# A change to a kernel

A Trainium2 kernel in Tile for eight cores. Each change is traced through the code before it is run; then its result is given, and at the end why.

## The inputs

From the reference program:

~~~python
kernel_name = 'mk_macaron_d1_jaxref_r8_86ccf9'
~~~

The reference program's inputs, by name, type and shape, before any split over the cores:

~~~text
L0_attn_hidden_states: bfloat16 [8, 256, 256]
L0_attn_Wq: bfloat16 [256, 256]
L0_attn_Wk: bfloat16 [256, 64]
L0_attn_Wv: bfloat16 [256, 64]
L0_attn_Wo: bfloat16 [256, 256]
L0_ffn_W_fc: bfloat16 [1024, 256]
L0_ffn_W_proj: bfloat16 [256, 1024]
~~~

## The kernel

This version passes the check below.

~~~python
import numpy as np
from contextlib import ExitStack
import ml_dtypes
from concourse import bass, mybir
from concourse.masks import make_identity
from concourse.replica_groups import PhysicalAddress, get_dma_mask_from_physical, logical_to_physical_core_id
BF = mybir.dt.bfloat16
F32 = mybir.dt.float32
ALU = mybir.AluOpType
ACTF = mybir.ActivationFunctionType
AX = mybir.AxisListType.X
ALL8 = ("core_a", "core_b", "hbm")
GROUPS = [list(range(8))]
EPS32 = float(np.finfo(np.float32).eps)
def input_shard_spec():
    return {
        "L0_attn_hidden_states": (ALL8, None, None),
        "L0_ffn_W_fc": (ALL8, None),
        "L0_ffn_W_proj": (None, ALL8),
    }
def rope_tables():
    freq = 1.0 / 10000.0 ** (np.arange(0, 8, 2, dtype=np.float32) / 8)
    ang = np.arange(256, dtype=np.float32)[None, :] * freq[:, None]
    cos, sin = np.cos(ang), np.sin(ang)
    tab = np.zeros((4, 32, 3, 256), np.float32)
    for e in range(8):
        c, s = cos[e // 2], sin[e // 2] * (1 if e % 2 else -1)
        tab[:, e, 0], tab[:, 16 + e, 0] = c, c
        tab[:, e, 1], tab[:, 16 + e, 1] = s, s
        tab[:, e, 2], tab[:, 16 + e, 2] = c, s
    tab[:, 8:16, 0] = 1.0
    tab[:, 8:16, 2] = 1.0
    return tab.reshape(128, 768).astype(ml_dtypes.bfloat16)
def kernel(tc, ins, outs):
    nc = tc.nc
    V, S, P, T = nc.vector, nc.scalar, nc.gpsimd, nc.tensor
    E = mybir.EngineType
    x_d, out = ins["L0_attn_hidden_states"], outs[0]
    table = nc.inline_tensor(rope_tables(), name="rope")
    with ExitStack() as es:
        one = es.enter_context(tc.sbuf_pool(name="one", bufs=1))
        psum = es.enter_context(tc.psum_pool(name="psum", bufs=2))
        def ps(tag, shape, dt=F32):
            return psum.tile(shape, dt, name=tag, tag=tag, bufs=dict(sc=4, mm=2, y=2)[tag])
        def sb(shape, dt, name):
            return one.tile(shape, dt, name=name)
        wfc = sb([128, 256], BF, "wfc")
        wpj = sb([128, 2, 128], BF, "wpj")
        x_in = sb([128, 2, 256], BF, "x_in")
        wq = sb([128, 2, 256], BF, "wq")
        wk = sb([128, 2, 64], BF, "wk")
        wv = sb([128, 2, 64], BF, "wv")
        wo = sb([128, 2, 256], BF, "wo")
        tab = sb([128, 3, 256], BF, "tab")
        cp = lambda ap: ap.rearrange("(c p) n -> p c n", p=128)
        nc.sync.dma_start(out=wfc[:], in_=ins["L0_ffn_W_fc"][:, :])
        nc.scalar.dma_start(out=wpj[:], in_=cp(ins["L0_ffn_W_proj"]))
        nc.sync.dma_start(out=x_in[:], in_=cp(x_d[0]))
        nc.sync.dma_start(out=wq[:], in_=cp(ins["L0_attn_Wq"]))
        nc.sync.dma_start(out=wk[:], in_=cp(ins["L0_attn_Wk"]))
        for c in range(2):
            nc.sync.dma_start(out=wo[:, c, :], in_=ins["L0_attn_Wo"].rearrange("(b c e) n -> c b e n", c=2, e=16)[c])
        nc.sync.dma_start(out=tab[:], in_=table[:, :].rearrange("p (k s) -> p k s", k=3))
        nc.sync.dma_start(out=wv[:], in_=cp(ins["L0_attn_Wv"]))
        es.enter_context(tc.manual_schedule(engines={E.PE, E.DVE, E.Activation, E.Pool}))
        S.preload_act_table_set("natural_log_exp_and_others")
        zero = sb([128, 512], BF, "zero")
        V.memset(zero[:], 0.0)
        cst = sb([128, 3], F32, "cst")
        V.memset(cst[:, 0:1], 4.0 * EPS32)
        V.memset(cst[:, 1:2], 1e-5)
        V.memset(cst[:, 2:3], -0.5)
        eps5 = cst[:, 1:2]
        def keep_warm(n):
            for _ in range(n):
                T.matmul(heat[:], lhsT=zero[:, 0:128], rhs=zero[:], start=True, stop=True)
        ident = sb([128, 128], BF, "ident")
        make_identity(nc, ident[:])
        ones = sb([128, 128], BF, "ones")
        mean1 = sb([128, 128], BF, "mean1")
        nsq = sb([128, 128], BF, "nsq")
        V.memset(ones[:], 1.0)
        V.memset(mean1[:], 1.0 / 256)
        V.memset(nsq[:], -1.0 / 128)
        wqx = sb([128, 2, 4, 4, 32], BF, "wqx")
        wkx = sb([128, 2, 2, 4, 32], BF, "wkx")
        wvc = sb([128, 2, 64], BF, "wvc")
        vaug = sb([128, 2, 4, 17], BF, "vaug")
        P.memset(wqx[:], 0.0)
        P.memset(wkx[:], 0.0)
        P.memset(vaug[:], 1.0)
        kz = sb([128, 4, 2, 128], BF, "kz")
        P.memset(kz[:], 0.0)
        ev1 = sb([128, 8, 2, 128], BF, "ev1")
        ev2 = sb([128, 8, 256], BF, "ev2")
        w1l = sb([128, 2, 128], BF, "w1l")
        w2l = sb([128, 256], BF, "w2l")
        def mm(shape, dt=F32):
            return ps("mm", shape, dt)
        def transpose2(dst, src, eng, w=128):
            tp = mm([128, 2, w], BF)
            for c in range(2):
                T.transpose(tp[:, c, :], src(c), ident[0:w, 0:w])
            (S.copy if eng is S else V.tensor_copy)(dst, tp[:])
        class Tern:
            def __init__(self, w3, name):
                self.w3 = w3
                self.sg, self.ab, self.sw, self.m = (sb([128, 64, 4], BF, f"{n}_{name}") for n in ("sg", "ab", "sw", "m"))
                self.q = sb([128, 256], BF, f"q_{name}")
                self.count = 64
                self.tot = sb([128, 4], F32, f"tot_{name}")
                self.sc = sb([128, 4], BF, f"sc_{name}")
                self.scb = self.sc[:].unsqueeze(1).to_broadcast([128, 64, 4])
            def act(self):
                S.activation(self.sg[:].rearrange("p e g -> p g e"), self.w3, ACTF.Sign)
                S.activation(self.ab[:].rearrange("p e g -> p g e"), self.w3, ACTF.Abs, scale=2.0)
            def total(self):
                V.tensor_reduce(self.tot[:], self.w3, axis=AX, op=ALU.add, apply_absolute_value=True)
            def act_sum(self):
                S.activation(self.sg[:].rearrange("p e g -> p g e"), self.w3, ACTF.Sign)
                for g in range(4):
                    S.activation(self.ab[:, :, g], self.w3[:, g, :], ACTF.Abs, scale=2.0, accum_out=self.tot[:, g:g + 1])
                self.count = 128
            def scale(self):
                V.tensor_scalar(self.sc[:], self.tot[:], 1.0 / self.count, 1e-8, op0=ALU.mult, op1=ALU.max)
            def signed(self):
                V.tensor_tensor(self.sw[:], self.sg[:], self.scb, op=ALU.mult)
            def mask(self):
                V.tensor_tensor(self.m[:], self.ab[:], self.scb, op=ALU.is_gt)
            def final(self, c):
                gs = slice(2 * c, 2 * c + 2)
                V.tensor_tensor(self.part(c).rearrange("p (g e) -> p e g", g=2), self.m[:, :, gs], self.sw[:, :, gs], op=ALU.mult)
            def part(self, c):
                return self.q[:, c * 128:(c + 1) * 128]
        fc = Tern(wfc[:].rearrange("p (g e) -> p g e", g=4), "fc")
        pj = Tern(wpj[:].rearrange("p c (g e) -> p (c g) e", g=2), "pj")
        xcT = sb([128, 2, 2, 128], BF, "xcT")
        xc = sb([128, 2, 256], BF, "xc")
        dg = sb([128, 2, 128], BF, "dg")
        class Ln1:
            def __init__(self, ck):
                self.ck = ck
                self.st, self.mv = sb([128, 6], F32, f"st_{ck}"), sb([128, 2], F32, f"mv_{ck}")
            def stats(self):
                V.bn_stats(self.st[:], x_in[:, self.ck, :])
            def aggr(self):
                V.bn_aggr(self.mv[:], self.st[:])
            def center(self):
                V.tensor_scalar(xc[:, self.ck, :], x_in[:, self.ck, :], self.mv[:, 0:1], None, op0=ALU.subtract)
            def floor(self):
                ve, c4 = sb([128, 1], F32, f"ve_{self.ck}"), sb([128, 1], F32, f"c4_{self.ck}")
                P.tensor_scalar(ve[:], self.mv[:, 1:2], 1e-5, None, op0=ALU.add)
                P.tensor_tensor(c4[:], ve[:], ve[:], op=ALU.mult)
                P.tensor_scalar(dg[:, self.ck, :], ident[:], c4[:], 1024 * EPS32, op0=ALU.mult, op1=ALU.mult)
            def transp(self, eng):
                transpose2(xcT[:, self.ck, :, :], lambda c: xc[:, self.ck, c * 128:(c + 1) * 128], eng)
        ln = [Ln1(0), Ln1(1)]
        cm = sb([128, 384], BF, "cm")
        def col_means():
            cps = mm([128, 384])
            for w_, o_, n_ in ((wq, 0, 256), (wk, 256, 64), (wv, 320, 64)):
                for c in range(2):
                    T.matmul(cps[:, o_:o_ + n_], lhsT=mean1[:], rhs=w_[:, c, :], start=c == 0, stop=c == 1)
            S.copy(cm[:], cps[:])
        cmq = cm[:, 0:256].rearrange("p (g j e) -> p j g e", g=4, j=4)
        cmk = cm[:, 256:320].rearrange("p (g e) -> p g e", g=4)
        def less(eng, dst, src, m):
            eng.tensor_tensor(dst, src, m, op=ALU.subtract)
        def prep_k():
            for c in range(2):
                srk = wk[:, c, :].rearrange("p (g e) -> p g e", g=4)
                dst = wkx[:, :, c, :, :]
                less(P, dst[:, 0, :, 0:16], srk, cmk)
                less(P, dst[:, 0, :, 16:24], srk[:, :, 0:8], cmk[:, :, 0:8])
                for par in range(2):
                    twice = lambda ap: ap[:, :, 1 - par:8:2].unsqueeze(2).to_broadcast([128, 4, 2, 4])
                    less(P, dst[:, 1, :, :].rearrange("p g (k e) -> p g k e", k=2)[:, :, :, par:8:2], twice(srk), twice(cmk))
        def prep_q(c):
            src = wq[:, c, :].rearrange("p (g j e) -> p j g e", g=4, j=4)
            less(V, wqx[:, c, :, :, 0:16], src, cmq)
            for par in range(2):
                less(P, wqx[:, c, :, :, 16 + par:24:2], src[:, :, :, 1 - par:8:2], cmq[:, :, :, 1 - par:8:2])
        def prep_v(c):
            less(V, wvc[:, c, :], wv[:, c, :], cm[:, 320:384])
        woc = sb([128, 2, 256], BF, "woc")
        wos = sb([128, 2], F32, "wos")
        def prep_o():
            V.tensor_reduce(wos[:], wo[:], axis=AX, op=ALU.add)
            V.tensor_scalar(wos[:], wos[:], 1.0 / 256, None, op0=ALU.mult)
            for c in range(2):
                V.tensor_scalar(woc[:, c, :], wo[:, c, :], wos[:, c:c + 1], None, op0=ALU.subtract)
        class Ffn:
            def __init__(self, xT, w, name):
                self.xT, self.w, self.name = xT, w, name
                self.r1, self.h, self.hh = (sb([128, 8, w], BF, f"{n}_{name}") for n in ("r1", "h", "hh"))
                self.z = {}
                self.vc = sb([w, 1], F32, f"ve_{name}"), sb([w, 1], F32, f"c4_{name}")
                self.lf = sb([w, 1], F32, f"fl_{name}"), sb([w, 1], F32, f"f_{name}")
                self.y = None
                self.x2q = sb([128, 2, w], BF, f"x2q_{name}")
            def cols(self, k):
                return slice(0, self.w) if k is None else slice(64 * k, 64 * k + 64)
            def rows(self, half):
                return slice(0, 8) if half is None else slice(4 * half, 4 * half + 4)
            def up(self, half, tag="mm", k=None):
                cs, rs = self.cols(k), self.rows(half)
                z = self.z[half, k] = ps(tag, [128, rs.stop - rs.start, cs.stop - cs.start])
                for r in range(rs.start, rs.stop):
                    for c in range(2):
                        T.matmul(z[:, r - rs.start, :], lhsT=ev1[:, r, c, :], rhs=self.xT[:, c, cs], start=c == 0, stop=c == 1)
            def relu(self, half, eng, k=None):
                dst, src = self.r1[:, self.rows(half), self.cols(k)], self.z[half, k][:]
                if eng is S:
                    S.activation(dst, src, ACTF.Relu)
                else:
                    V.tensor_scalar(dst, src, 0.0, None, op0=ALU.max)
            def times_self(self, eng, dst, src, half, k):
                at = (slice(None), self.rows(half), self.cols(k))
                if eng is S:
                    S.activation(dst[at], src[at], ACTF.Square)
                else:
                    eng.tensor_tensor(dst[at], src[at], src[at], op=ALU.mult)
            def square(self, half, eng=None, k=None):
                self.times_self(eng or V, self.h, self.r1, half, k)
            def square2(self, half, eng=None, k=None):
                self.times_self(eng or V, self.hh, self.h, half, k)
            def down_t(self, half):
                if half == 0:
                    self.y = ps("y", [128, 2, self.w])
                    T.matmul(self.y[:], lhsT=zero[:, 0:128], rhs=zero[:, 0:2 * self.w], start=True, stop=False)
                for r in range(4 * half, 4 * half + 4):
                    for d in range(2):
                        T.matmul(self.y[:, d, :], lhsT=ev2[:, r, d * 128:(d + 1) * 128], rhs=self.h[:, r, :],
                                 start=False, stop=r == 7 and d == 1)
            def power_t(self, half, ck):
                if half == 0:
                    self.ms = ps("sc", [128, self.w])
                    T.matmul(self.ms[:], lhsT=ones[:], rhs=dg[:, ck, :], start=True, stop=False)
                for r in range(4 * half, 4 * half + 4):
                    T.matmul(self.ms[:], lhsT=ones[:], rhs=self.hh[:, r, :], start=False, stop=r == 7)
            def squares(self, k=None, eng=P):
                cs = self.cols(k)
                eng.tensor_tensor(self.x2q[:, :, cs], self.xT[:, :, cs], self.xT[:, :, cs], op=ALU.mult)
            def variance(self):
                self.vg = ps("sc", [self.w, 2])
                for c in range(2):
                    T.matmul(self.vg[:, 1:2], lhsT=self.x2q[:, c, :], rhs=mean1[:, 0:1], start=c == 0, stop=c == 1)
            def power(self, half):
                for r in range(4 * half, 4 * half + 4):
                    T.matmul(self.vg[:, 0:1], lhsT=self.hh[:, r, :], rhs=ones[:, 0:1], start=r == 0, stop=r == 7)
            def down(self, half, tag="y"):
                if self.y is None:
                    self.y = ps(tag, [self.w, 256])
                for r in range(4 * half, 4 * half + 4):
                    T.matmul(self.y[:], lhsT=self.h[:, r, :], rhs=ev2[:, r, :], start=r == 0, stop=r == 7)
            def floor(self):
                ve, self.c4 = self.vc
                V.tensor_scalar(ve[:], self.vg[:, 1:2], 1e-5, None, op0=ALU.add)
                V.scalar_tensor_tensor(self.c4[:], ve[:], 4.0 * EPS32, ve[:], op0=ALU.mult, op1=ALU.mult)
            def factor(self):
                l, self.f = self.lf
                S.activation(l[:], self.vg[:, 0:1], ACTF.Ln, scale=4.0 / 1024, bias=self.c4[:])
                S.activation(self.f[:], l[:], ACTF.Exp, scale=-0.5)
            def add(self, dst, res):
                V.scalar_tensor_tensor(dst, self.y[:], self.f[:], res, op0=ALU.mult, op1=ALU.add)
        u1 = sb([128, 2, 2, 128], BF, "u1")
        x1T = sb([128, 2, 2, 128], BF, "x1T")
        xnT = sb([128, 2, 2, 128], BF, "xnT")
        x1c = sb([128, 2, 2, 128], BF, "x1c")
        qsb = sb([128, 4, 256], BF, "qsb")
        f1 = [Ffn(xcT[:, ck, :, :], 128, f"1{ck}") for ck in range(2)]
        rows = {}
        def row_ln(key, src, **kw):
            l = rows[key] = sb([128, 128], F32, f"rl_{key}")
            S.activation(l[:], src, ACTF.Ln, **kw)
        def row_exp(key):
            f = sb([128, 128], F32, f"rf_{key}")
            S.activation(f[:], rows[key][:], ACTF.Exp, scale=-0.5)
            rows[key] = f[:].unsqueeze(1).to_broadcast([128, 2, 128])
        def f_ln(ck):
            row_ln(f"f{ck}", f1[ck].ms[:], scale=4.0 / 1024)
        def f_exp(ck):
            row_exp(f"f{ck}")
        def half_ffn(ck):
            V.tensor_tensor(u1[:, ck, :, :], f1[ck].y[:], rows[f"f{ck}"], op=ALU.mult)
        def residual(ck):
            V.tensor_tensor(x1T[:, ck, :, :], u1[:, ck, :, :], xcT[:, ck, :, :], op=ALU.add)
        sq, m2 = (sb([128, 2, 2, 128], BF, "sq"), sb([128, 2, 128], BF, "m2"))
        mps, e2 = [None, None], [None, None]
        def mean(ck, tag):
            mps[ck] = ps(tag, [128, 128])
            for c in range(2):
                T.matmul(mps[ck][:], lhsT=mean1[:], rhs=u1[:, ck, c, :], start=c == 0, stop=c == 1)
        def sq_x(ck, eng):
            if eng is S:
                S.activation(sq[:, ck, :, :], x1T[:, ck, :, :], ACTF.Square)
            else:
                V.tensor_tensor(sq[:, ck, :, :], x1T[:, ck, :, :], x1T[:, ck, :, :], op=ALU.mult)
        def sq_mean(ck):
            S.activation(m2[:, ck, :], mps[ck][:], ACTF.Square)
        def var(ck, tag):
            e2[ck] = ps(tag, [128, 128])
            for c in range(2):
                T.matmul(e2[ck][:], lhsT=mean1[:], rhs=sq[:, ck, c, :], start=c == 0, stop=False)
            T.matmul(e2[ck][:], lhsT=nsq[:], rhs=m2[:, ck, :], start=False, stop=True)
        def n_ln(ck):
            row_ln(f"n{ck}", e2[ck][:], bias=eps5)
        def n_exp(ck):
            row_exp(f"n{ck}")
        def center_x(ck):
            V.tensor_tensor(x1c[:, ck, :, :], x1T[:, ck, :, :], mps[ck][:].unsqueeze(1).to_broadcast([128, 2, 128]), op=ALU.subtract)
        def norm_x(ck):
            P.tensor_tensor(xnT[:, ck, :, :], x1T[:, ck, :, :], rows[f"n{ck}"], op=ALU.mult)
        tabn = sb([128, 2, 3, 128], F32, "tabn")
        def table_k(ck):
            V.tensor_tensor(tabn[:, ck, 0:2, :], tab[:, 0:2, ck * 128:(ck + 1) * 128], rows[f"n{ck}"], op=ALU.mult)
        def table_q(ck):
            P.tensor_tensor(tabn[:, ck, 2, :], tab[:, 2, ck * 128:(ck + 1) * 128], rows[f"n{ck}"][:, 0, :], op=ALU.mult)
        x1t = sb([128, 2, 256], BF, "x1t")
        def residual_t(ck):
            xt = ps("y", [128, 256])
            T.matmul(xt[:], lhsT=ident[:], rhs=x_in[:, ck, :], start=True, stop=False)
            for c in range(2):
                T.matmul(xt[:, c * 128:(c + 1) * 128], lhsT=u1[:, ck, c, :], rhs=ident[:], start=False, stop=c == 1)
            S.copy(x1t[:, ck, :], xt[:])
        kps, qps, vps = [None, None], [None, None], [None, None]
        def proj_k(ck, tag):
            kps[ck] = ps(tag, [128, 2, 128])
            for ab in range(2):
                for c in range(2):
                    T.matmul(kps[ck][:, ab, :], lhsT=wkx[:, ab, c, :, :], rhs=x1T[:, ck, c, :], start=c == 0, stop=c == 1)
        def proj_q(ck, n, *tags):
            qps[ck] = []
            for j0 in range(0, 4, n):
                t = ps(tags[j0 // n], [128, n, 128])
                for j in range(n):
                    for c in range(2):
                        T.matmul(t[:, j, :], lhsT=wqx[:, c, j0 + j, :, :], rhs=x1T[:, ck, c, :], start=c == 0, stop=c == 1)
                qps[ck].append(t)
        def proj_v(ck, tag, eng):
            vps[ck] = ps(tag, [128, 64])
            for c in range(2):
                T.matmul(vps[ck][:], lhsT=xnT[:, ck, c, :], rhs=wvc[:, c, :], start=c == 0, stop=c == 1)
            (S.copy if eng is S else V.tensor_copy)(vaug[:, ck, :, 0:16], vps[ck][:].rearrange("p (g e) -> p g e", g=4))
        ktmp = sb([128, 2, 2, 128], BF, "ktmp")
        def rope_k(ck):
            V.tensor_tensor(ktmp[:, ck, :, :], kps[ck][:], tabn[:, ck, 0:2, :], op=ALU.mult)
        def add_k(ck, g, eng):
            row = slice(32 * g, 32 * g + 32)
            eng.tensor_tensor(kz[row, g, ck, :], ktmp[row, ck, 0, :], ktmp[row, ck, 1, :], op=ALU.add)
        def rope_q(ck, a=0, b=128):
            V.tensor_tensor(qsb[:, :, ck * 128 + a:ck * 128 + b], qps[ck][0][:, :, a:b], tabn[:, ck, 2:3, a:b].to_broadcast([128, 4, b - a]), op=ALU.mult)
        CH = [(64 * i, 64) for i in range(4)]
        pt = [sb([128, 2, 4, 4, w], BF, f"pt_{i}") for i, (_, w) in enumerate(CH)]
        def score(i, gs, ts):
            s0, w = CH[i]
            g, m, t0, n = gs.start, gs.stop - gs.start, ts.start, ts.stop - ts.start
            t = ps("sc", [128, n, m, 4, w])
            for b in range(m):
                for k in range(n):
                    T.matmul(t[:, k, b, :, :], lhsT=kz[:, g + b, t0 + k, :], rhs=qsb[:, :, s0:s0 + w], start=True, stop=True)
            S.activation(pt[i][:, ts, gs, :, :], t[:], ACTF.Exp, scale=0.25)
        o = [None] * 4
        every = [sb([128, 8, 256], BF, "every_0")] + [sb([64, 8, 256], BF, f"every_{i}") for i in (1, 2)]
        onT2, x2T2, x2, fin = ([sb(shape, dt, f"{n}_{f}") for f in range(2)] for n, shape, dt in (
            ("onT", [128, 2, 128], BF), ("x2T", [128, 2, 128], BF), ("x2", [128, 256], F32), ("fin", [128, 256], BF)))
        half_of = lambda t, i: t[s0_f(i)][:, :, CH[i][0] % 128:CH[i][0] % 128 + CH[i][1]]
        s0_f = lambda i: CH[i][0] // 128
        onT, x2T = [half_of(onT2, i) for i in range(4)], [half_of(x2T2, i) for i in range(4)]
        blank = sb([128, 512], BF, "blank")
        f2 = [Ffn(x2T2[f][:], 128, f"2{f}") for f in range(2)]
        def pv(i):
            o[i] = ps("y", [128, 8, 17])
            for g in range(4):
                for b in range(2):
                    for tch in range(2):
                        T.matmul(o[i][:, 2 * g + b, :], lhsT=pt[i][:, tch, g, 2 * b:2 * b + 2, :].rearrange("p c s -> p (c s)"), rhs=vaug[:, tch, g, :], start=tch == 0, stop=tch == 1)
        def inv_o(i):
            rec = sb([128, CH[i][1] // 8], F32, f"rec_{i}")
            V.reciprocal(rec[:], o[i][:, :, 16])
            return rec
        def norm_o(i, rec):
            n = CH[i][1] // 8
            on = sb([128, n, 16], BF, f"on_{i}")
            V.tensor_tensor(on[:], o[i][:, :, 0:16], rec[:].unsqueeze(2).to_broadcast([128, n, 16]), op=ALU.mult)
            return on[:].rearrange("p h e -> p (h e)")
        def turn_o(i, onf):
            tp = mm([128, 128], BF)
            T.transpose(tp[:], onf, ident[:])
            V.tensor_copy(onT[i], tp[:].rearrange("p (c s) -> p c s", c=2))
        def proj_t(i):
            s0, w = CH[i]
            xp = mm([128, 2, w])
            for d in range(2):
                for c in range(2):
                    T.matmul(xp[:, d, :], lhsT=woc[:, c, d * 128:(d + 1) * 128], rhs=onT[i][:, c, :], start=c == 0, stop=c == 1)
            V.tensor_tensor(x2T[i], xp[:], x1c[:, s0 // 128, :, s0 % 128:s0 % 128 + w], op=ALU.add)
        def proj(f, tag="y", eng=S):
            y2 = ps(tag, [128, 256])
            T.matmul(y2[:], lhsT=ident[:], rhs=x1t[:, f, :], start=True, stop=False)
            for c in range(2):
                T.matmul(y2[:], lhsT=onT2[f][:, c, :], rhs=wo[:, c, :], start=False, stop=c == 1)
            return lambda: (S.copy if eng is S else V.tensor_copy)(x2[f][:], y2[:])
        good = sb([128, 2, 32], BF, "good")
        NF = 16
        bad, mine, seen, flag = sb([NF, 64], BF, "bad"), sb([NF, 32], BF, "mine"), sb([NF, 8, 32], BF, "seen"), sb([1, 1], F32, "flag")
        V.memset(mine[:], 0.0)
        def inside(i, rec):
            n = CH[i][1] // 8
            cs = slice(n * i, n * i + n)
            P.tensor_scalar(good[:, 0, cs], rec[:], 1e-25, None, op0=ALU.is_gt)
            P.tensor_scalar(good[:, 1, cs], rec[:], 1e25, None, op0=ALU.is_lt)
        def count():
            tot = ps("mm", [NF, 64])
            T.matmul(tot[:], lhsT=ones[:, 0:NF], rhs=good[:].rearrange("p a n -> p (a n)"), start=True, stop=True)
            return tot
        def raise_flag(tot):
            V.tensor_scalar(bad[:], tot[:], 127.5, None, op0=ALU.is_lt, op1=ALU.add, accum_out=mine[:, 0:1])
        def any_flag():
            V.tensor_reduce(flag[:], seen[0:1, :, :], axis=mybir.AxisListType.XY, op=ALU.add)
        def load_flag():
            return nc.values_load(flag[:].bitcast(mybir.dt.int32), engines=[E.PE, E.DVE, E.Activation, E.Pool, E.SP], min_val=0, max_val=2 ** 31 - 1,
                                  skip_runtime_bounds_check_because="a count, as the bits of a float that is not negative")
        def exact():
            with tc.For_i(0, 4, 1) as g:
                one_g = bass.ds(g, 1)
                oes = ps("y", [128, 2, 4, 17])
                for ck in range(2):
                    for b in range(2):
                        sc = ps("sc", [128, 2, 256])
                        for c in range(2):
                            T.matmul(sc[:, c, :], lhsT=qsb[:, 2 * b + c, ck * 128:(ck + 1) * 128], rhs=kz[:, one_g, :, :].rearrange("p g t s -> p (g t s)"), start=True, stop=True)
                        top, pe, pT = ex_m[b], ex_p[b], ex_t[b]
                        V.tensor_reduce(top[:], sc[:], axis=AX, op=ALU.max)
                        V.tensor_scalar(top[:], top[:], -0.25, None, op0=ALU.mult)
                        tp = mm([128, 2, 2, 128], BF)
                        for c in range(2):
                            S.activation(pe[:, c, :], sc[:, c, :], ACTF.Exp, scale=0.25, bias=top[:, c:c + 1])
                            for t in range(2):
                                T.transpose(tp[:, c, t, :], pe[:, c, t * 128:(t + 1) * 128], ident[:])
                        V.tensor_copy(pT[:], tp[:])
                        for c in range(2):
                            for t in range(2):
                                T.matmul(oes[:, ck, 2 * c + b, :], lhsT=pT[:, c, t, :], rhs=vaug[:, t, one_g, :].rearrange("p g e -> p (g e)"), start=t == 0, stop=t == 1)
                    V.reciprocal(ex_r[:], oes[:, ck, :, 16])
                    V.tensor_tensor(ex_o[:, ck, :, one_g, :, :].rearrange("p c g b e -> p c (g b) e"), oes[:, ck, :, 0:16].rearrange("p (c b) e -> p c b e", c=2),
                                    ex_r[:].rearrange("p (c b) -> p c b", c=2).unsqueeze(3).to_broadcast([128, 2, 2, 16]), op=ALU.mult)
            for ck in range(2):
                transpose2(onT2[ck][:], lambda c: ex_o[:, ck, c, :, :, :].rearrange("p g b e -> p (g b e)"), V)
        ex_m, ex_r = [sb([128, 2], F32, f"ex_m{b}") for b in range(2)], sb([128, 4], F32, "ex_r")
        ex_o = sb([128, 2, 2, 4, 2, 16], BF, "ex_o")
        ex_p = [sb([128, 2, 256], BF, f"ex_p{b}") for b in range(2)]
        ex_t = [sb([128, 2, 2, 128], BF, f"ex_t{b}") for b in range(2)]
        with tc.collective(replica_groups=GROUPS, shared_outs=[ev1[:], ev2[:]], sems=2) as cc:
            a, b = cc.sems
            heat = ps("y", [128, 512])
            keep_warm(7)
            fc.act()
            fc.total()
            fc.scale()
            fc.signed()
            fc.mask()
            for c in range(2):
                fc.final(c)
            pj.act_sum()
            for c in range(2):
                tp = mm([128, 128], BF)
                T.transpose(tp[:], fc.part(c), ident[:])
                (S.copy, V.tensor_copy)[c](w1l[:, c, :], tp[:])
                if c == 0:
                    ln[0].stats()
            n1 = cc.remote_dma_broadcast_einops(ev1[:], w1l[:], remote_sem=a, repeat="R p c f -> S p R c f")
            pj.scale()
            ln[0].aggr()
            pj.signed()
            pj.mask()
            ln[0].center()
            for c in range(2):
                pj.final(c)
            keep_warm(2)
            col_means()
            ln[0].transp(S)
            ln[1].stats()
            transpose2(w2l[:].rearrange("p (c d) -> p c d", c=2), pj.part, S)
            ln[1].aggr()
            ln[1].center()
            n2 = cc.remote_dma_broadcast_einops(ev2[:], w2l[:], remote_sem=b, repeat="R p f -> S p R f")
            ln[0].floor()
            ln[1].transp(S)
            ln[1].floor()
            cc.wait_inc(a, n1, acquire=[ev1[:]])
            cc.wait_inc(b, n2, acquire=[ev2[:]])
        prep_k()
        for c in range(2):
            prep_q(c)
            prep_v(c)
        prep_o()
        for ck in range(2):
            for half in range(2):
                f1[ck].up(half, "sc")
        for ck in range(2):
            for half in range(2):
                f1[ck].relu(half, S)
        f1[0].square(0)
        f1[0].square(1)
        f1[0].square2(0)
        f1[0].square2(1)
        f1[0].down_t(0)
        f1[0].down_t(1)
        f1[0].power_t(0, 0)
        f1[0].power_t(1, 0)
        f_ln(0)
        f_exp(0)
        f1[1].square(0)
        f1[1].square(1)
        f1[1].square2(0)
        f1[1].square2(1)
        f1[1].down_t(0)
        f1[1].down_t(1)
        half_ffn(0)
        residual(0)
        sq_x(0, V)
        mean(0, "mm")
        sq_mean(0)
        f1[1].power_t(0, 1)
        f1[1].power_t(1, 1)
        f_ln(1)
        var(0, "mm")
        proj_k(0, "sc")
        proj_q(0, 4, "sc")
        center_x(0)
        n_ln(0)
        f_exp(1)
        n_exp(0)
        residual_t(0)
        half_ffn(1)
        residual(1)
        table_k(0)
        table_q(0)
        mean(1, "mm")
        sq_x(1, S)
        sq_mean(1)
        rope_k(0)
        residual_t(1)
        rope_q(0, 0, 64)
        var(1, "mm")
        add_k(0, 0, V)
        add_k(0, 1, V)
        add_k(0, 2, P)
        add_k(0, 3, P)
        norm_x(0)
        proj_k(1, "y")
        n_ln(1)
        n_exp(1)
        rope_q(0, 64, 128)
        table_k(1)
        rope_k(1)
        add_k(1, 0, V)
        add_k(1, 1, V)
        add_k(1, 2, P)
        add_k(1, 3, P)
        table_q(1)
        low, high, both = slice(0, 2), slice(2, 4), slice(0, 2)
        one_g = [slice(g, g + 1) for g in range(4)]
        recs, onf = [None] * 4, [None] * 4
        def finish(i):
            recs[i] = inv_o(i)
            onf[i] = norm_o(i, recs[i])
        for i in range(2):
            for gs in (low, high):
                score(i, gs, slice(0, 1))
        proj_q(1, 4, "y")
        rope_q(1)
        center_x(1)
        norm_x(1)
        proj_v(0, "mm", V)
        for gs in (low, high):
            score(0, gs, slice(1, 2))
        proj_v(1, "mm", V)
        for gs in (low, high):
            score(1, gs, slice(1, 2))
        score(2, one_g[0], both)
        V.memset(blank[:], 0.0)
        for e in every:
            n = e.shape[0]
            nc.sync.dma_start(out=e[:].rearrange("p (a b) f -> p a (b f)", b=2), in_=blank[0:n, :].unsqueeze(1).to_broadcast([n, 4, 512]))
        pv(0)
        finish(0)
        inside(0, recs[0])
        score(2, one_g[1], both)
        score(2, one_g[2], both)
        pv(1)
        recs[1] = inv_o(1)
        turn_o(0, onf[0])
        onf[1] = norm_o(1, recs[1])
        inside(1, recs[1])
        score(2, one_g[3], both)
        score(3, one_g[0], both)
        proj_t(0)
        f2[0].squares(0)
        turn_o(1, onf[1])
        score(3, one_g[1], both)
        proj_t(1)
        f2[0].squares(1)
        score(3, one_g[2], both)
        f2[0].up(None, "sc", 0)
        f2[0].relu(None, V, 0)
        score(3, one_g[3], both)
        pv(2)
        finish(2)
        f2[0].square(None, V, 0)
        f2[0].up(None, "sc", 1)
        f2[0].relu(None, S, 1)
        pv(3)
        recs[3] = inv_o(3)
        turn_o(2, onf[2])
        f2[0].square2(None, S, 0)
        evac0 = proj(0, "sc")
        onf[3] = norm_o(3, recs[3])
        inside(2, recs[2])
        inside(3, recs[3])
        f2[0].square(None, V, 1)
        proj_t(2)
        f2[1].squares(0)
        turn_o(3, onf[3])
        evac0()
        f2[0].variance()
        pieces = [(0, 0, 128), (1, 0, 64), (1, 64, 64)]
        def send(cc, i):
            f, p0, n = pieces[i]
            return cc.remote_dma_broadcast_einops(every[i][:], fin[f][p0:p0 + n, :], remote_sem=cc.sems[i], repeat="R p f -> S p R f")
        def route(arm, rank):
            first = arm.logical - arm.logical % 8
            phys = lambda r: logical_to_physical_core_id(first + r, arm.node_id_4, trn_type="TRN2")
            return PhysicalAddress.from_phys(phys(0)), get_dma_mask_from_physical(phys(rank), phys(0))
        def store(i):
            f, p0, n = pieces[i]
            nc.sync.dma_start(out=out[:, f * 128 + p0:f * 128 + p0 + n, :].rearrange("r p d -> p r d"), in_=every[i][:])
        with tc.collective(replica_groups=GROUPS, shared_outs=[e[:] for e in every] + [seen[:]], sems=4) as cc:
            f2[0].down(0)
            f2[0].floor()
            f2[0].square2(None, V, 1)
            proj_t(3)
            f2[1].squares(1)
            f2[1].up(None, "sc", 0)
            f2[1].relu(None, S, 0)
            tot = count()
            raise_flag(tot)
            nf = cc.remote_dma_broadcast_einops(seen[:], mine[:], remote_sem=cc.sems[3], repeat="R p f -> S p R f")
            f2[1].up(0, "sc", 1)
            f2[1].relu(0, S, 1)
            f2[1].up(1, "sc", 1)
            f2[1].relu(1, S, 1)
            f2[0].power(0)
            f2[0].power(1)
            f2[0].factor()
            f2[1].square(None, V, 0)
            f2[0].down(1)
            f2[1].square(0, V, 1)
            f2[1].square(1, V, 1)
            f2[1].square2(None, V, 0)
            f2[0].add(fin[0][:], x2[0][:])
            f2[1].variance()
            evac1 = proj(1, "mm")
            f2[1].square2(0, S, 1)
            f2[1].square2(1, S, 1)
            evac1()
            f2[1].floor()
            f2[1].down(0, "sc")
            f2[1].power(0)
            f2[1].power(1)
            f2[1].factor()
            f2[1].down(1)
            f2[1].add(fin[1][:], x2[1][:])
            for arm in tc.SwitchCoreId([E.Pool], n=256):
                rank = arm.logical % 8
                to, mask = route(arm, rank)
                for i, (f, p0, n) in enumerate(pieces):
                    cc.remote_dma(every[i][:, rank, :], fin[f][p0:p0 + n, :], remote_sem=cc.sems[i], pid=to.pnc, routing_id=to.rid, dma_engine_mask=mask)
                if rank == 0:
                    for i in range(3):
                        cc.wait_inc(cc.sems[i], sum(route(arm, r)[1].bit_count() for r in range(8)), acquire=[every[i][:]])
            cc.wait_inc(cc.sems[3], nf, acquire=[seen[:]])
        for i in range(3):
            store(i)
        any_flag()
        redo = load_flag()
        with tc.If(redo > 0):
            exact()
            for i in range(4):
                proj_t(i)
            for f in range(2):
                g = f2[f]
                g.y = None
                g.squares(None, V)
                for half in range(2):
                    g.up(half, "sc")
                    g.relu(half, S)
                    g.square(half)
                    g.square2(half)
                    g.down(half)
                g.variance()
                for half in range(2):
                    g.power(half)
                g.floor()
                g.factor()
                proj(f)()
                g.add(fin[f][:], x2[f][:])
            with tc.collective(replica_groups=GROUPS, shared_outs=[e[:] for e in every], sems=3) as cc:
                ns = [send(cc, i) for i in range(3)]
                for i in range(3):
                    cc.wait_inc(cc.sems[i], ns[i], acquire=[every[i][:]])
            for i in range(3):
                store(i)
~~~

## The check

Each version is built for the chip and then run in the instruction-level simulator with its race detector on. The run must end, and the outputs must be finite and agree with the reference within bounds. A version can fail by a data race, a semaphore race, a deadlock, NaN or inf, wrong values, a read of memory that it has not written, or a refusal by the build. The simulator fills memory that was never written with NaN and refuses most reads of bytes that still belong to an earlier tile. Tile gives a tile its slot at its first write; tiles of one tag take their slots in the order in which the code first writes them, while other ready work may be reordered; a deadlock over slots is found when the kernel is built.

## Change 1, to the kernel above

~~~diff
--- before.py
+++ after.py
@@ -311,11 +311,9 @@
             V.tensor_tensor(x1c[:, ck, :, :], x1T[:, ck, :, :], mps[ck][:].unsqueeze(1).to_broadcast([128, 2, 128]), op=ALU.subtract)
         def norm_x(ck):
             P.tensor_tensor(xnT[:, ck, :, :], x1T[:, ck, :, :], rows[f"n{ck}"], op=ALU.mult)
-        tabn = sb([128, 2, 3, 128], F32, "tabn")
-        def table_k(ck):
-            V.tensor_tensor(tabn[:, ck, 0:2, :], tab[:, 0:2, ck * 128:(ck + 1) * 128], rows[f"n{ck}"], op=ALU.mult)
-        def table_q(ck):
-            P.tensor_tensor(tabn[:, ck, 2, :], tab[:, 2, ck * 128:(ck + 1) * 128], rows[f"n{ck}"][:, 0, :], op=ALU.mult)
+        tabn = sb([128, 2, 1, 128], F32, "tabn")
+        def table_q(ck, eng):
+            eng.tensor_tensor(tabn[:, ck, 0, :], tab[:, 2, ck * 128:(ck + 1) * 128], rows[f"n{ck}"][:, 0, :], op=ALU.mult)
         x1t = sb([128, 2, 256], BF, "x1t")
         def residual_t(ck):
             xt = ps("y", [128, 256])
@@ -342,14 +340,15 @@
             for c in range(2):
                 T.matmul(vps[ck][:], lhsT=xnT[:, ck, c, :], rhs=wvc[:, c, :], start=c == 0, stop=c == 1)
             (S.copy if eng is S else V.tensor_copy)(vaug[:, ck, :, 0:16], vps[ck][:].rearrange("p (g e) -> p g e", g=4))
-        ktmp = sb([128, 2, 2, 128], BF, "ktmp")
+        ktmp, ksum = sb([128, 2, 2, 128], F32, "ktmp"), sb([128, 2, 128], F32, "ksum")
         def rope_k(ck):
-            V.tensor_tensor(ktmp[:, ck, :, :], kps[ck][:], tabn[:, ck, 0:2, :], op=ALU.mult)
-        def add_k(ck, g, eng):
+            V.tensor_tensor(ktmp[:, ck, :, :], kps[ck][:], tab[:, 0:2, ck * 128:(ck + 1) * 128], op=ALU.mult)
+            V.tensor_tensor(ksum[:, ck, :], ktmp[:, ck, 0, :], ktmp[:, ck, 1, :], op=ALU.add)
+        def norm_k(ck, g, eng):
             row = slice(32 * g, 32 * g + 32)
-            eng.tensor_tensor(kz[row, g, ck, :], ktmp[row, ck, 0, :], ktmp[row, ck, 1, :], op=ALU.add)
+            eng.tensor_tensor(kz[row, g, ck, :], ksum[row, ck, :], rows[f"n{ck}"][row, 0, :], op=ALU.mult)
         def rope_q(ck, a=0, b=128):
-            V.tensor_tensor(qsb[:, :, ck * 128 + a:ck * 128 + b], qps[ck][0][:, :, a:b], tabn[:, ck, 2:3, a:b].to_broadcast([128, 4, b - a]), op=ALU.mult)
+            V.tensor_tensor(qsb[:, :, ck * 128 + a:ck * 128 + b], qps[ck][0][:, :, a:b], tabn[:, ck, :, a:b].to_broadcast([128, 4, b - a]), op=ALU.mult)
         CH = [(64 * i, 64) for i in range(4)]
         pt = [sb([128, 2, 4, 4, w], BF, f"pt_{i}") for i, (_, w) in enumerate(CH)]
         def score(i, gs, ts):
@@ -528,38 +527,35 @@
         var(0, "mm")
         proj_k(0, "sc")
         proj_q(0, 4, "sc")
-        center_x(0)
+        rope_k(0)
         n_ln(0)
         f_exp(1)
         n_exp(0)
         residual_t(0)
         half_ffn(1)
+        table_q(0, V)
+        norm_k(0, 2, P)
+        norm_k(0, 3, P)
+        norm_k(0, 0, V)
+        norm_k(0, 1, V)
+        rope_q(0, 0, 64)
         residual(1)
-        table_k(0)
-        table_q(0)
         mean(1, "mm")
         sq_x(1, S)
         sq_mean(1)
-        rope_k(0)
         residual_t(1)
-        rope_q(0, 0, 64)
+        rope_q(0, 64, 128)
+        proj_k(1, "y")
+        norm_x(0)
         var(1, "mm")
-        add_k(0, 0, V)
-        add_k(0, 1, V)
-        add_k(0, 2, P)
-        add_k(0, 3, P)
-        norm_x(0)
-        proj_k(1, "y")
+        rope_k(1)
         n_ln(1)
         n_exp(1)
-        rope_q(0, 64, 128)
-        table_k(1)
-        rope_k(1)
-        add_k(1, 0, V)
-        add_k(1, 1, V)
-        add_k(1, 2, P)
-        add_k(1, 3, P)
-        table_q(1)
+        norm_k(1, 0, V)
+        norm_k(1, 1, V)
+        norm_k(1, 2, P)
+        norm_k(1, 3, P)
+        table_q(1, P)
         low, high, both = slice(0, 2), slice(2, 4), slice(0, 2)
         one_g = [slice(g, g + 1) for g in range(4)]
         recs, onf = [None] * 4, [None] * 4
@@ -571,6 +567,7 @@
                 score(i, gs, slice(0, 1))
         proj_q(1, 4, "y")
         rope_q(1)
+        center_x(0)
         center_x(1)
         norm_x(1)
         proj_v(0, "mm", V)
~~~

### Trace

1. The diff, in order.
   - `tabn` shrinks to `[128, 2, 1, 128]` F32. `table_k` goes. `table_q` takes an engine and writes index 0.
   - `ktmp` becomes F32 and `ksum` `[128, 2, 128]` F32 is new. `rope_k` multiplies `kps` by the raw `tab` and adds the two planes into `ksum`. `norm_k` replaces `add_k` and multiplies a 32-row slice of `ksum` by `rows["n.."]` into `kz`. `rope_q` reads `tabn[:, ck, :, a:b]`.
   - In the schedule, `rope_k(0)` moves up to where `center_x(0)` stood. `table_q(0, V)`, the four `norm_k(0, ..)` calls and `rope_q(0, 0, 64)` come before `residual(1)`. `rope_q(0, 64, 128)`, `proj_k(1, "y")`, `norm_x(0)`, `var(1, "mm")`, `rope_k(1)`, `n_ln(1)`, `n_exp(1)` and `norm_k(1, ..)` follow.
   - `center_x(0)` moves down to just before `center_x(1)`, after `rope_q(1)`. It reads the PSUM tile `mps[0]`, tag "mm".

2. Shapes and values. Formerly kz = kps0·(cos·n) + kps1·(sin·n); now it is (kps0·cos + kps1·sin)·n. The factor n varies along the free dimension, the token, so the two are equal. `tabn[:, ck, :, a:b]` has shape [128, 1, b-a] and broadcasts to [128, 4, b-a], as `tabn[:, ck, 2:3, a:b]` did. `rows["n0"][row, 0, :]` is [32, 128], matching `ksum[row, ck, :]` and `kz[row, g, ck, :]`. The algebra holds.

3. Operand legality. `rope_k` has one PSUM input, `kps`, and one SBUF input, `tab`, on VectorE; the Trainium skill's PSUM page allows at most one PSUM tensor input for such an instruction. `norm_k` on Pool reads only `ksum` and the row factor, both SBUF. Both inputs of each `norm_k` start at partition 32g, the same quadrant. The F32 change in `ktmp` and the new `ksum` add 2 KiB per partition, and `tabn` gives back 2 KiB, so space is essentially unchanged.

4. Are new reads written first? `ksum[:, 0]` is written by `rope_k(0)`, before any `norm_k(0, ..)`. `rows["n0"]` becomes the broadcast AP in `n_exp(0)`, which precedes `table_q(0, V)` and `norm_k(0, ..)`. For chunk 1, `rope_k(1)` and `n_exp(1)` precede `norm_k(1, ..)`. The off-diagonal rows of `kz` still come from `P.memset(kz[:], 0.0)`. No gap.

5. Tags "sc" and "y". `proj_k(0, "sc")` and `proj_q(0, 4, "sc")` are released by `rope_k(0)` and `rope_q(0, 64, 128)`, both before the first `score`. For "y" (2 slots): `residual_t(0)` takes the slot freed by `half_ffn(0)`; `residual_t(1)` takes that of `f1[1].y`, freed by `half_ffn(1)`; `proj_k(1, "y")` takes the slot of `xt` 0 after its `S.copy`; `proj_q(1, 4, "y")` takes the slot of `xt` 1. Every release is earlier on its engine than anything that needs it. Closed.

6. Tag "mm" has two slots: `bufs=dict(sc=4, mm=2, y=2)[tag]`. The order of first writes here is `mean(0)`, `var(0)`, `mean(1)`, `var(1)`, `proj_v(0)`, `proj_v(1)`. Before the change:
   - `mps[0]` takes slot A. Its readers are `sq_mean(0)` and `center_x(0)`, the latter at the front of the section.
   - `e2[0]` takes slot B, and `n_ln(0)` is its last reader.
   - `mps[1]` and `e2[1]` then take A and B in some order, because both earlier tiles are finished with.

7. The same by hand after the change.
   - `mps[0]` in slot A now has its last reader, `center_x(0)`, after `rope_q(1)`.
   - `e2[0]` in slot B is freed by `n_ln(0)`.
   - `mean(1, "mm")`: slot A is still held, so `mps[1]` takes B. Its readers are `sq_mean(1)` and `center_x(1)`, the latter also late.
   - `var(1, "mm")`: `e2[1]` needs a third tile. A waits for `center_x(0)` and B for `center_x(1)`. A tile is released after all its accessors, so `e2[1]` cannot be written until one of those two has run.

8. Can `center_x(0)` run before `var(1)`? Its data are ready: `x1T[0]` comes from `residual(0)` and `mps[0]` from `mean(0)`. By data alone it could go early. The kernel, however, has entered `tc.manual_schedule(engines={E.PE, E.DVE, E.Activation, E.Pool})`, which names DVE, so the DVE stream should follow the written order. In that order these DVE instructions precede `center_x(0)`: `rope_k(1)`, `norm_k(1, 0, V)`, `norm_k(1, 1, V)` and `rope_q(1)`. The Trainium skill's PSUM page also states that the VectorE queue is strict FIFO, so a waiting instruction there is not passed.

9. Following the chain. `norm_k(1, 0, V)` reads `rows["n1"]`, produced by `n_exp(1)` from `n_ln(1)`, which reads `e2[1][:]`. `e2[1]` is written by `var(1)` on PE, which waits for a "mm" slot. That slot is released by `center_x(0)` or `center_x(1)`, both behind `norm_k(1, 0, V)` on DVE. The cycle is: `var(1)` → slot → `center_x(0)` → DVE order → `norm_k(1, 0, V)` → `n_exp(1)` → `n_ln(1)` → `var(1)`. `rope_q(1)` closes a second one, since it reads `tabn` from `table_q(1, P)`, which also needs `rows["n1"]`.

10. Could another slot break it? Earlier "mm" tiles (`cps`, the transposes) are done and give no third slot. `e2[1]` cannot share a slot with `mps[1]`, because `center_x(1)` is even later. In the passing order `center_x(0)` stood before all of this, so only `mps[1]` was held while `var(1)` ran.

11. Remaining places. `norm_x(0)` on Pool needs only `x1T[0]` and `rows["n0"]`, and `proj_v(0)` comes after it. The tail of the kernel is untouched, and the collectives are not affected.

12. Weighing. The arithmetic, operands and fresh reads all close. The moved `center_x(0)` leaves both "mm" slots held while `var(1)` asks for one, and the DVE order puts the release behind a consumer of `var(1)`. Given the manual order on DVE this holds on every schedule. The forecast is a deadlock over slots, found when the kernel is built; only a scheduler free to lift `center_x(0)` ahead on DVE would escape it.

Verdict before the run: it deadlocks (chance of passing: 5 in 100).

### Result

The version deadlocked.

~~~text
concourse.bass_interp.DeadlockException: Deadlock detected!
Tile mm_517 (needed by I-518, InstMatmult from kernel.py::304) is waiting for a slot of tag 'mm' (without tag= or offset=, a tile's tag is its name) of pool 'psum' (bufs=2); all of that tag's slots are held by mm_445, mm_500.
If the tiles on a line above must be live at the same time, raise bufs= for their tag or give some of them another tag.
Core 0, ins I-519, InstMatmult from kernel.py::304 deadlocked waiting for instruction I-518, InstMatmult from kernel.py::304 to start in instruction I-519
Core 0, ins I-520, InstMatmult from kernel.py::305 deadlocked waiting for instruction I-519, InstMatmult from kernel.py::304 to start in instruction I-520
Core 0, ins I-524, InstActivation from kernel.py::275 deadlocked waiting for instruction I-520, InstMatmult from kernel.py::305 to complete in instruction I-524
Core 0, ins I-526, InstActivation from kernel.py::278 deadlocked waiting for instruction I-524, InstActivation from kernel.py::275 to complete in instruction I-526
Core 0, ins I-527, InstTensorTensor from kernel.py::349 deadlocked waiting for instruction I-526, InstActivation from kernel.py::278 to complete in instruction I-527
Core 0, ins I-528, InstTensorTensor from kernel.py::349 deadlocked waiting for instruction I-526, InstActivation from kernel.py::278 to complete in instruction I-528
Core 0, ins I-528, InstTensorTensor from kernel.py::349 deadlocked waiting for instruction I-527, InstTensorTensor from kernel.py::349 to start in instruction I-528
Core 0, ins I-530, InstTensorTensor from kernel.py::349 deadlocked waiting for instruc
~~~

## Trying a fix

Step 9 of the trace found this fault: `mm_517` is `e2[1]`, whose first matmul is I-518 in `var(1, "mm")`. `mm_445` and `mm_500` are `mps[0]` and `mps[1]`. I-527 and I-528 are `norm_k(1, 0, V)` and `norm_k(1, 1, V)`, ahead of the late `center_x(0)`.

~~~diff
--- before.py
+++ after.py
@@ -548,4 +548,5 @@
         proj_k(1, "y")
         norm_x(0)
+        center_x(0)
         var(1, "mm")
         rope_k(1)
@@ -568,5 +569,4 @@
         proj_q(1, 4, "y")
         rope_q(1)
-        center_x(0)
         center_x(1)
         norm_x(1)
~~~

`center_x(0)` needs only `x1T[0]` and `mps[0]`, and now precedes `var(1, "mm")`, so one "mm" slot is released without any result of `var(1)`. `mps[1]` keeps the other until `center_x(1)`, which precedes `proj_v(1, "mm", V)`; `proj_v(0)` can take the slot of `e2[1]` after `n_ln(1)`. No tile or byte is added. The remaining risk is a fault in the new K path that the deadlock hid, and its operands and "sc" and "y" slots recount cleanly. Chance of passing: 93 in 100.

The patched version passed the check.

The run confirms that moving `center_x(0)` breaks the cycle and that the new K path passes the check; the patched version was not run on a chip. Both hunks make one move, so the patch cures the fault. It gives up the late place of `center_x(0)`, which now stands before `rope_k(1)` on VectorE, and keeps the rest of the change. Just before `rope_k(0)`, where the call stood before the change, is another place the code allows.

## Why change 1 failed

A slot must be freed by an instruction that does not depend on the tile waiting for it. Here `mm=2` in the code and the message's wait for a slot show it broken. Before the change, `center_x(0)` stood ahead of `mean(1, "mm")`, so `mps[0]` was released without any result of `var(1, "mm")`. `center_x(1)` may stay late, because then only `mps[1]` is held.

On a chip. The build stops while the instructions are being ordered, so no program exists and nothing reaches a chip.

The trace in hindsight. The forecast of a deadlock was right. Steps 7 to 9 decided it. Step 8 rested partly on a reading of `tc.manual_schedule`, whose behaviour is not printed; "I-527 ... to start in instruction I-528" supports that order, though `center_x(0)` itself does not appear in the printed part. Step 3's space count holds: 1 KiB for `ktmp`, 1 KiB for `ksum`, 2 KiB back from `tabn`. The second cycle in step 9, by `rope_q(1)` and `table_q(1, P)`, needs the same late `center_x(0)` and is absent from the patched version.

To carry over. When a change moves the last reader of a tile later in its engine's order, count the tag's slots at each later first write. Then check that the freeing instruction does not depend, by data or by engine order, on the tile that is waiting.
